# A change to a kernel

A Trainium2 kernel in raw Bass. Each change is traced through the code before it is run; then its result is given, and at the end why.

## The inputs

From the reference program:

~~~python
kernel_name = 'mk_flamingo_gated_d1_seqx_r4_e0b8fb'
~~~

The reference program's inputs, by name, type and shape:

~~~text
x: float32 [8, 512, 512]
ctx_2048: float32 [8, 1601, 512]
mask_BxS2_bk0: bool [8, 1601]
g_xattn: float32 [1]
g_ffn: float32 [1]
L0_ffn_w_gate: float32 [2048, 512]
L0_ffn_w_up: float32 [2048, 512]
L0_ffn_w_down: float32 [512, 2048]
~~~

## The kernel

This version passes the check below. Parts that the changes do not touch are left out, as marked.

~~~python
from contextlib import ExitStack
import concourse.bass as bass
from concourse import mybir
F32 = mybir.dt.float32
F32R = mybir.dt.float32r
BF16 = mybir.dt.bfloat16
I32 = mybir.dt.int32
U8 = mybir.dt.uint8
ALU = mybir.AluOpType
ACT = mybir.ActivationFunctionType
AX = mybir.AxisListType
NB = 8
NT = 4
T = NB * NT
D = 512
DC = D // 128
M = 1601
NS = 13
HEAD = M - 12 * 128
I = 2048
EPS = 1e-5
SCALE = float(D) ** -0.5
NEG = 1e30
MAGIC = 12582912.0
# ... lines 25 to 31 left out
class Queues:
# ... lines 33 to 36 left out
    def op(self, eng, fn, waits=(), inc=None, by=1):
        def run(e):
            for s, v in waits:
                if v > 0:
                    e.wait_ge(s.h, v)
            ins = fn(e)
            if inc is not None:
                ins.then_inc(inc.h, by)
        self.q[eng].append(run)
        if inc is not None:
            inc.n += by
    def plain(self, eng, fn):
        self.q[eng].append(fn)
    def begin(self, eng, j):
        def run(e):
            cm = e.If(self.live[eng] > j)
            cm.__enter__()
            self.open[eng].append(cm)
# ... lines 55 to 66 left out
def flamingo(nc, x, ctxt, mask, gx, gf, wg_d, wu_d, wd_d, ident_d, lower_d, slots_d, rows_d, out):
# ... lines 68 to 70 left out
    with ExitStack() as ctx:
        def sb(name, shape, dt):
            return ctx.enter_context(nc.sbuf_tensor(name, shape, dt))
        def sem(name):
            return Sem(ctx.enter_context(nc.semaphore(name)))
# ... lines 76 to 78 left out
        S = sb("S", [128, NS, 512], F32)
# ... lines 80 to 94 left out
        ident = sb("ident", [128, 128], F32)
        ones = sb("ones", [128, 128], F32)
        onesr = sb("onesr", [128, 2], F32R)
        mk = sb("mk", [104, 128], U8)
        fl = sb("fl", [104, 1], F32)
        slotc = sb("slotc", [128, NS], F32)
        mT = sb("mT", [128, NB, NS], F32)
        pf = sb("pf", [128, 2, NB, NS], F32)
        bias = sb("bias", [128, NB * NS], F32)
        rI = sb("rI", [1, NB * NS], I32)
        nI = sb("nI", [1, NB], I32)
# ... lines 106 to 112 stand in the diff
        nw = sb("nw", [128, 3, NT], F32)
        rst = sb("rst", [128, 3, NT], F32)
        nb = sb("nb", [128, 3, NT], F32)
        fo = sb("fo", [128, 2, NT], F32)
        wacc = sb("wacc", [128, 12], F32)
# ... lines 118 to 125 stand in the diff
        sg_ = sb("sg_", [128, T, 2], F32)
        hp = sb("hp", [128, T, 4], F32)
        hm = sb("hm", [128, T], F32)
        hs = sb("hs", [128, T], F32)
        hi = sb("hi", [128, T], F32)
        hf = sb("hf", [128, T], F32)
        magic = sb("magic", [128, 2], F32)
        tick = sb("tick", [128, 1], F32)
        P = ctx.enter_context(nc.psum_tensor("P", [128, 8, 512], F32))
        with ExitStack() as part:
            stw = part.enter_context(nc.sbuf_tensor("stw", [128, 2, 2048], F32))
            junk = part.enter_context(nc.sbuf_tensor("junk", [128, 2048], BF16))
        with ExitStack() as part:
            wd = part.enter_context(nc.sbuf_tensor("wd", [128, 16, D], BF16))
            hqT = part.enter_context(nc.sbuf_tensor("hqT", [128, 2, 16, 128], BF16))
        xTh, xTl = xT[:, 0], xT[:, 1]
# ... lines 142 to 148 stand in the diff
        mkf = Sf[0:104, 4736:4864]
        lower = Sf[0:104, 4864:5072]
# ... lines 151 to 156 stand in the diff
        c_in, c_mk0, c_mk, c_g = sem("c_in"), sem("c_mk0"), sem("c_mk"), sem("c_g")
        c_one = sem("c_one")
        c_v, c_pe = sem("c_v"), sem("c_pe")
# ... lines 160 to 166 stand in the diff
        s_kt, s_h, s_l = sem("s_kt"), sem("s_h"), sem("s_l")
        s_k1 = [sem(f"s_k1_{j}") for j in range(NS)]
        s_k2 = [sem(f"s_k2_{j}") for j in range(NS)]
        s_qk, s_ss, s_tt, s_mx = (sem(n) for n in ("s_qk", "s_ss", "s_tt", "s_mx"))
        s_bx, s_dg, s_bm = sem("s_bx"), sem("s_dg"), sem("s_bm")
        s_kc, s_kn, s_sub, s_ex, s_pc, s_p, s_pv = (
            sem(n) for n in ("s_kc", "s_kn", "s_sub", "s_ex", "s_pc", "s_p", "s_pv"))
        s_fi, s_fin, s_tk = sem("s_fi"), sem("s_fin"), sem("s_tk")
        b_v, b_xn, b_xi, b_xr, b_xq = (sem(n) for n in ("b_v", "b_xn", "b_xi", "b_xr", "b_xq"))
        b_xt = [sem(f"b_xt{i}") for i in range(2)]
        b_g, b_u, b_sg, b_hh, b_hp, b_hm, b_hr, b_hq = (
            sem(n) for n in ("b_g", "b_u", "b_sg", "b_hh", "b_hp", "b_hm", "b_hr", "b_hq"))
        b_ht = [sem(f"b_ht{i}") for i in range(2)]
        b_d, b_y = sem("b_d"), sem("b_y")
        s_out = [sem(f"s_out{b}") for b in range(NB)]
# ... lines 182 to 185 left out
        def load_x(b):
            waits = [(s_wq, 10)] if b == 2 else [(s_wq, 11)] if b == 3 else [(s_out[b - 4], 16 * NT)] if b >= 4 else []
            s = NT * b % RING
            op("sp", lambda e: e.dma_start(xr[:, s:s + NT, :], x_t[b]), waits=waits, inc=s_x[b], by=16)
        op("sp", lambda e: e.dma_start(ident[:, :], ident_d), inc=c_in, by=16)
        load_x(0)
        op("sp", lambda e: e.dma_start(lower[:, :], lower_d), inc=c_in, by=16)
        op("sp", lambda e: e.dma_start(slotc[:, :], slots_d), inc=c_in, by=16)
        op("sp", lambda e: e.dma_start(rowc[:, :], rows_d), inc=c_in, by=16)
        places = [stw[:, 0], stw[:, 1], h[:, 0], xr[:, 8:12, :].rearrange("p t d -> p (t d)"),
                  xr[:, 12:16, :].rearrange("p t d -> p (t d)"), h[:, 1]]
        def stage(k):
            return places[k % NW]
        def load_chunk(k):
            m, c = divmod(k, 4)
            dst = stage(k)
# ... lines 202 to 204 left out
            else:
                w = wd_d[128 * c:128 * c + 128, :]
            op("sp", lambda e: e.dma_start(dst, w), waits=[(s_wq, k - NW + 1)], inc=s_wl[k % NW], by=16)
        for k in range(NW):
            load_chunk(k)
# ... lines 210 to 229 stand in the diff
               waits=[(c_v, 3), (c_in, 64)], inc=c_pe)
            op("pe", lambda e: e.matmul(P[:, 5, 0:208], fb, lower[:, :], start=True, stop=True), inc=c_pe)
            op("pe", lambda e: e.matmul(P[:, 7, 0:2], ones[0:1, :], g2[:, :], start=True, stop=True),
               waits=[(c_g, 32)], inc=c_pe)
            op("act", lambda e: e.activation(tg[:, :], P[:, 7, 0:2], ACT.Tanh), waits=[(c_pe, 3)], inc=c_tg)
            op("act", lambda e: e.activation(onesr[:, :], ones[:, 0:2], ACT.Copy), waits=[(c_one, 1)], inc=c_tg)
            dv(lambda e: e.tensor_copy(mT[:, :, 0:12], P[:, TB, 0:96].rearrange("p (b c) -> p b c", b=NB)), [(c_pe, 1)])
            dv(lambda e: e.tensor_copy(mT[:, :, 12], P[:, TB, 96:104]))
            dv(lambda e: e.tensor_copy(pf[:, :, :, :], P[:, 5, 0:208].rearrange("p (a b c) -> p a b c", a=2, b=NB)),
               [(c_pe, 2)])
# ... lines 240 to 261 stand in the diff
                e.wait_ge(c_tab.h, 1)
                Q.live[eng] = e.value_load(nI[0:1, b:b + 1], min_val=0, max_val=NS)
            Q.plain(eng, run)
        def fill(eng, sems, count):
            def run(e):
                e.drain().then_inc(sems[0].h, count)
                for s in sems[1:]:
                    e.sem_inc(s.h, count)
            Q.plain(eng, run)
# ... lines 271 to 273 left out
        def stats_end(r, used):
# ... lines 275 to 291 left out
            pn(lambda e: e.tensor_tensor(a, rst[:, r, :], mv[:, r, :, 0], ALU.mult))
            pn(lambda e: e.tensor_scalar(nb[:, r, :], a, -1.0, None, ALU.mult), inc=s_rs)
# ... lines 294 to 299 left out
        def stats2(b, t):
            stats_tile(NT * b + t, [(s_fin, NT * b + t + 1)])
            if t == NT - 1:
                ln2[b] = stats_end(1 + b % 2, [(b_xn, NT * (b - 1))])
        def weight_abs(k):
            op("act", lambda e: e.activation(junk[:, :], stage(k), ACT.Abs, accum_out=wacc[:, k:k + 1]),
               waits=[(s_wl[k % NW], 16 * (k // NW + 1)), (s_ab, s_ab.n)], inc=s_ab)
        def weight_scale(m):
            op("dve", lambda e: e.tensor_reduce(wsum[:, m:m + 1], wacc[:, 4 * m:4 * m + 4], AX.X, ALU.add),
               waits=[(s_ab, 4 * m + 4)], inc=s_ws)
            op("pool", lambda e: e.partition_all_reduce(wtot[:, m:m + 1], wsum[:, m:m + 1], 128,
                                                        bass.bass_isa.ReduceOp.add),
               waits=[(s_ws, m + 1)], inc=s_wa)
# ... lines 313 to 338 stand in the diff
                dst = wd[:, :, 128 * c:128 * c + 128]
            op("sp", lambda e: e.dma_start_transpose(dst, w), waits=[(s_wq, k + 1)], inc=turned(k)[0], by=16)
            if k + NW < 12:
                load_chunk(k + NW)
        def turn_blocks(src, bank, waits):
            def tr(e):
                for c in range(DC):
                    ins = e.transpose(P[:, bank, 128 * c:128 * c + 128], src[:, 128 * c:128 * c + 128], ident[:, :])
                return ins
            op("pe", tr, waits=waits + [(c_in, 64)], inc=s_kt)
        def split(bank, dst_h, dst_l, waits):
            ps = P[:, bank, :].rearrange("p (c n) -> p c n", c=DC)
            op("act", lambda e: e.activation(dst_h, ps, ACT.Copy), waits=[(s_kt, s_h.n + 1)] + waits, inc=s_h)
            op("dve", lambda e: e.tensor_tensor(dst_l, ps, dst_h.bitcast(F32), ALU.subtract),
               waits=[(s_h, s_h.n)], inc=s_l)
        def query_norm(b, t):
# ... lines 355 to 363 stand in the diff
            def run(e):
                for s in sems[j:high]:
                    if b:
                        e.wait_ge(s.h, 16 * b)
                    e.sem_inc(s.h, 16)
            Q.plain("sp", run)
        def load_rows(b, j, waits, s):
            def run(e):
                e.wait_ge(c_tab.h, 1)
                for w, v in waits:
                    if v > 0:
                        e.wait_ge(w.h, v)
                row = e.value_load(rI[0:1, NS * b + j:NS * b + j + 1], min_val=0, max_val=NB * M - 128)
                e.dma_start(kr[:, j % KR, :], ctx_rows[bass.ds(row, 128), :]).then_inc(s.h, 16)
            Q.plain("sp", run)
        def loads(b, low, high, waits, sems):
            load_live("sp", b)
            def one(j):
                load_rows(b, j, waits(j), sems[j])
            def tail(eng, j):
                if j < high:
                    fill_loads(sems, b, j, high)
# ... lines 386 to 398 left out
        def scores(b):
            n0 = NS * b
# ... lines 401 to 403 left out
            def turn(j):
                if j == 0:
                    at["k"] = s_kt.n
                waits = [(s_k1[j], 16 * (b + 1)), (s_l, at["k"] + max(j - 1, 0)), (b_y, NT * (b - 2))]
# ... lines 408 to 410 left out
            def parts(j):
                split(KTB[j % 2], kTh[:, j % 2], kTl[:, j % 2], [(s_qk, n0 + j - 1) if j >= 2 else (s_pv, n0)])
            def qk(j):
                base = at["k"]
                def run(e):
                    k = 0
                    for c in range(DC):
                        for kk, xx in ((kTh, xTh), (kTh, xTl), (kTl, xTh)):
                            ins = e.matmul(P[:, ST[j % 2], :], kk[:, j % 2, c, :], xx[:, c, :],
                                           start=(k == 0), stop=(k == 3 * DC - 1))
                            k += 1
                    return ins
                op("pe", run, waits=[(s_l, base + j + 1), (s_ss, n0 + max(j - 1, 0)), (s_fi, s_fi.n)], inc=s_qk)
            def store(j):
# ... lines 425 to 453 stand in the diff
                    fill(eng, sems, NS - j)
            def body(j):
                turn(j)
# ... lines 457 to 465 stand in the diff
                for e_ in engines:
# ... lines 467 to 485 stand in the diff
            def room(j):
                return [(s_kn, n0 + j - KR + 1) if j >= KR else (s_kt, seen)]
            def keys(j):
                op("act", lambda e: e.activation(kh[:, j % 2, :], kr[:, j % KR, :], ACT.Copy),
                   waits=[(s_k2[j], 16 * (b + 1)), (s_pv, n0 + j - 1) if j >= 2 else (s_qk, n0 + NS)], inc=s_kc)
                op("pool", lambda e: e.tensor_tensor(kl[:, j % 2, :], kr[:, j % KR, :], kh[:, j % 2, :].bitcast(F32),
                                                     ALU.subtract),
                   waits=[(s_kc, n0 + j + 1)], inc=s_kn)
            def sub(j):
                op("dve", lambda e: e.tensor_tensor(S[:, j, :], S[:, j, :], P[:, TB, :], ALU.subtract),
                   waits=[(s_bm, b + 1), (s_ss, n0 + j + 1)], inc=s_sub)
            def exp(j):
                op("act", lambda e: e.activation(S[:, j, :], S[:, j, :], ACT.Exp),
                   waits=[(s_sub, n0 + j + 1)], inc=s_ex)
            def parts(j):
                op("dve", lambda e: e.tensor_copy(ph[:, j % 2, :], S[:, j, :]),
                   waits=[(s_ex, n0 + j + 1), (s_pv, n0 + max(j - 1, 0))], inc=s_pc)
                op("dve", lambda e: e.tensor_tensor(pl[:, j % 2, :], S[:, j, :], ph[:, j % 2, :].bitcast(F32),
                                                    ALU.subtract),
                   waits=[(s_pc, n0 + j + 1)], inc=s_p)
            def pv(j):
                n = b_hh.n
                free = [(b_hh, n - 1), (b_hh, n - 1), (b_sg, n), (b_hh, n)] if n and j == 0 else [None] * NT
                for t in range(NT):
                    def run(e, t=t):
                        a, z = ph[:, j % 2, 128 * t:128 * t + 128], pl[:, j % 2, 128 * t:128 * t + 128]
                        for k, (w, v) in enumerate(((a, kh), (a, kl), (z, kh))):
                            ins = e.matmul(P[:, O[t], :], w, v[:, j % 2, :], start=(j == 0 and k == 0), stop=(k == 2),
                                           skip_group_check=True)
                            if k != 1:
                                ins = e.matmul(P[:, SUM, 2 * t:2 * t + 2], w, onesr[:, :],
                                               start=(j == 0 and k == 0 and t == 0), stop=(k == 2),
                                               skip_group_check=True)
# ... lines 519 to 525 stand in the diff
                if eng == "pe":
                    pv(j - 1)
                if j < NS:
                    fill(eng, sems[eng], NS - j)
            def body(j):
# ... lines 531 to 535 left out
            def others():
# ... lines 537 to 541 left out
                for s in (s_sub, s_pc, s_p, s_ex, s_kc, s_kn, s_pv):
                    s.n = n0 + NS
            return (lambda: loads(b, 0, KR, room, s_k2), lambda: keys(0), lambda: sub(0), lambda: exp(0),
                    lambda: parts(0), others)
        def silu_table(b):
            op("act", lambda e: e.activation(tick[:, :], ones[:, 0:1], ACT.Silu), waits=[(s_tk, b)], inc=s_tk)
        def readout(b):
            op("dve", lambda e: e.reciprocal(fo[:, 0, :], P[:, SUM, 0:2 * NT].rearrange("p (t a) -> p t a", a=2)[:, :, 0]),
               waits=[(s_pv, NS * (b + 1)), (s_fin, NT * b)], inc=s_fi)
            op("dve", lambda e: e.tensor_scalar(fo[:, 1, :], fo[:, 0, :], vld[:, b:b + 1], None, ALU.mult),
               waits=[(s_fi, s_fi.n)], inc=s_fi)
            for t in range(NT):
                op("dve", lambda e, t=t: e.scalar_tensor_tensor(
                    tile(NT * b + t), P[:, O[t], :], fo[:, 1, t:t + 1], tile(NT * b + t), ALU.mult, ALU.add),
                   waits=[(s_fi, s_fi.n)] if t == 0 else [], inc=s_fin)
        def pre_norm(i):
            b, t = divmod(i, NT)
            r = 1 + b % 2
            op("act", lambda e: e.activation(xn[:, i % 2, :], tile(i), ACT.Identity, bias=nb[:, r, t:t + 1],
                                             scale=rst[:, r, t:t + 1]),
               waits=[(s_rs, ln2[b]), (b_xq, i - 1)], inc=b_xn)
        def pre_max(i):
            op("dve", lambda e: e.tensor_reduce(am[:, i:i + 1], xn[:, i % 2, :], AX.X, ALU.max,
                                                apply_absolute_value=True),
               waits=[(b_xn, i + 1)], inc=b_v)
# ... lines 567 to 578 stand in the diff
            op("sp", lambda e: e.dma_start_transpose(xqT[:, i % 2], xq[:, :]),
               waits=[(b_xq, i + 1), (b_u, 4 * (i - 1))], inc=b_xt[i % 2], by=16)
        def gate_up(i, q, fin=0, turned=0):
            n = 4 * i + q
            for w, bank, s, m in ((wg, n % 2, b_g, 0), (wu, 2 + n % 2, b_u, 1)):
                def run(e, w=w, bank=bank):
                    for c in range(DC):
                        ins = e.matmul(P[:, bank, :], xqT[:, i % 2, c, :], w[:, 4 * q:4 * q + 4, c, :],
                                       start=(c == 0), stop=(c == DC - 1))
                    return ins
                waits = [(b_xt[i % 2], 16 * (i // 2 + 1)), (s_fin, fin and fin + 2 * q + m + 1), (s_l, turned)] + all_turned(m)
                waits.append((b_sg, n - 1) if m == 0 else (b_hh, n - 1))
                op("pe", run, waits=waits, inc=s)
        def silu(i, q):
            n = 4 * i + q
            op("act", lambda e: e.activation(sg[:, n % 2, :], P[:, n % 2, :], ACT.Silu, scale=sg_[:, i, 0:1]),
               waits=[(b_g, n + 1), (b_hh, n - 1), (b_xi, 2 * i + 2)], inc=b_sg)
        def hidden(i, q):
            n = 4 * i + q
            op("dve", lambda e: e.scalar_tensor_tensor(h[:, i % 2, 512 * q:512 * q + 512], P[:, 2 + n % 2, :],
                                                       sg_[:, i, 1:2], sg[:, n % 2, :], ALU.mult, ALU.mult),
               waits=[(b_u, n + 1), (b_sg, n + 1), (b_hq, 2 * (i - 1)), (s_wq, 12 if i else 9)], inc=b_hh)
        def hid_max(i, q):
            op("dve", lambda e: e.tensor_reduce(hp[:, i, q:q + 1], h[:, i % 2, 512 * q:512 * q + 512], AX.X, ALU.max,
                                                apply_absolute_value=True),
               waits=[(b_hh, 4 * i + q + 1)], inc=b_hp)
        def hid_scale(i):
            op("dve", lambda e: e.tensor_reduce(hm[:, i:i + 1], hp[:, i, :], AX.X, ALU.max),
               waits=[(b_hp, 4 * i + 4)], inc=b_hm)
# ... lines 608 to 618 stand in the diff
               waits=[(b_hr, 2 * i + a + 1)] + ([(b_ht[(i - 1) % 2], 16 * ((i - 1) // 2 + 1))] if i else []), inc=b_hq)
            if a == 1:
                op("sp", lambda e: e.dma_start_transpose(hqT[:, i % 2], hq[:, :]),
                   waits=[(b_hq, 2 * i + 2), (b_d, i - 1), (s_ab, 12)], inc=b_ht[i % 2], by=16)
        def bank(i):
            return KTB[0] if i % NT == NT - 1 and i // NT + 2 < NB else DB
        def down(i):
            def run(e):
                for c in range(16):
                    ins = e.matmul(P[:, bank(i), :], hqT[:, i % 2, c, :], wd[:, c, :], start=(c == 0), stop=(c == 15))
                return ins
            op("pe", run, waits=[(b_ht[i % 2], 16 * (i // 2 + 1)), (b_y, i), (s_l, s_l.n) if bank(i) == KTB[0] else (s_sub, s_sub.n)] + all_turned(2), inc=b_d)
        def finish(i):
            op("dve", lambda e: e.scalar_tensor_tensor(tile(i), P[:, bank(i), :], hf[:, i:i + 1], tile(i), ALU.mult, ALU.add),
               waits=[(b_d, i + 1)], inc=b_y)
# ... lines 634 to 678 stand in the diff
        pre_cast(0)
        pre_norm(1)
# ... lines 681 to 686 stand in the diff
            live = i < T
            att = live and b < NB
            more = live and c < NB
            if att and t == 0:
                k_load, k_turn, k_parts, k_others = scores(b)
                k_load()
            if att and t == 1:
                v_load, v_keys, v_sub, v_exp, v_parts, v_others = values(b)
                v_load()
            for q in range(4):
                if live:
# ... lines 698 to 718 stand in the diff
                        hid_round(i - 1, 1)
                    elif q <= 2:
# ... lines 721 to 741 stand in the diff
                        stats2(b, 2 * q)
                        stats2(b, 2 * q + 1)
                    if more and (t, q) in ((2, 1), (3, 0), (3, 2)):
                        query_norm(c, 1 + ((2, 1), (3, 0), (3, 2)).index((t, q)))
                    if more and (t, q) in ((3, 0), (3, 2)):
# ... lines 747 to 777 stand in the diff
                load_x(g + 3)
        def end(e):
            for s in s_out:
                e.wait_ge(s.h, 16 * NT)
        Q.plain("sp", end)
        block = ctx.enter_context(nc.Block())
        def play(name):
            def run(e):
                for f in Q.q[name]:
                    f(e)
            return run
# ... lines 789 to 793 left out
def kernel(x, ctx_2048, mask_BxS2_bk0, g_xattn, g_ffn, L0_ffn_w_gate, L0_ffn_w_up, L0_ffn_w_down):
# ... lines 795 to 799 left out
    lower = np.zeros((104, 2, NB, NS), np.float32)
# ... lines 801 to 818 left out
~~~

## The check

Each version is built for the chip and then run in the instruction-level simulator with its race detector on. The run must end, and the outputs must be finite and agree with the reference within bounds. A version can fail by a data race, a semaphore race, a deadlock, NaN or inf, wrong values, a read of memory that it has not written, or a refusal by the build. The simulator fills memory that was never written with NaN and refuses most reads of bytes that still belong to an earlier tile.

## Change 1, to the kernel above

~~~diff
--- before.py
+++ after.py
@@ -106,7 +106,7 @@
         vld = sb("vld", [128, NB], F32)
         g2 = sb("g2", [1, 2], F32)
         tg = sb("tg", [128, 2], F32)
-        mx = sb("mx", [128, NB, NT, NS], F32)
+        mrun = sb("mrun", [128, 512], F32)
         bmx = sb("bmx", [128, NT], F32)
         bst = sb("bst", [128, NT, 6], F32)
         mv = sb("mv", [128, 3, NT, 2], F32)
@@ -118,8 +118,7 @@
         wsum = sb("wsum", [128, 3], F32)
         wtot = sb("wtot", [128, 3], F32)
         ws = sb("ws", [128, 3], F32)
-        thr = sb("thr", [128, 3, 2], F32)
-        cw = sb("cw", [128, 3], F32)
+        winv = sb("winv", [128, 3], F32)
         am = sb("am", [128, T], F32)
         xs = sb("xs", [128, T], F32)
         xi = sb("xi", [128, T], F32)
@@ -142,7 +141,7 @@
         kTh = kh[:, :, :].rearrange("p r (c n) -> p r c n", c=DC)
         kTl = kl[:, :, :].rearrange("p r (c n) -> p r c n", c=DC)
         Sf = S[:, :, :].rearrange("p a b -> p (a b)")
-        E = Sf[:, 0:NB * NS * NS].rearrange("p (b j c) -> p b j c", b=NB, j=NS)
+        E = Sf[0:1, 0:NB * NS * NS].rearrange("p (b j c) -> p b j c", b=NB, j=NS)
         EM = Sf[:, 1536:1536 + NB * NS * NS].rearrange("p (b j c) -> p b j c", b=NB, j=NS)
         ER = Sf[0:1, 3072:3072 + NB * NS * NS].rearrange("p (b j c) -> p b j c", b=NB, j=NS)
         fb = Sf[0:104, 4608:4736]
@@ -151,6 +150,7 @@
         rowc = Sf[0:1, 5072:5176]
         rS = Sf[0:1, 5176:5280]
         mS = Sf[:, 5280:5384]
+        pm = Sf[:, 5384:5488].rearrange("p (b c) -> p b c", b=NB)
         O = [0, 2, 1, 3]
         ST, TB, SUM, DB = [5, 7], 6, 7, 6
         QT, KTB = [5, 7], [4, 3]
@@ -160,7 +160,8 @@
         c_tab, c_tg = sem("c_tab"), sem("c_tg")
         s_x = [sem(f"s_x{b}") for b in range(NB)]
         s_wl = [sem(f"s_wl{c}") for c in range(NW)]
-        s_ab, s_ws, s_wa, s_wq, s_vw = (sem(n) for n in ("s_ab", "s_ws", "s_wa", "s_wq", "s_vw"))
+        s_ab, s_ws, s_wa, s_wr, s_wm, s_wq, s_vw = (
+            sem(n) for n in ("s_ab", "s_ws", "s_wa", "s_wr", "s_wm", "s_wq", "s_vw"))
         s_wt = [[sem(f"s_wt{m}{r}") for r in range(2)] for m in range(3)]
         s_st_, s_pn, s_rs = sem("s_st_"), sem("s_pn"), sem("s_rs")
         s_xn = sem("s_xn")
@@ -210,20 +211,20 @@
         load_x(1)
         op("pool", lambda e: e.memset(mk[:, :], 0), inc=c_mk0)
         op("pool", lambda e: e.memset(ones[:, :], 1.0), inc=c_one)
-        op("pool", lambda e: e.memset(mx[:, :, :, :], -3e38), inc=c_one)
         op("pool", lambda e: e.memset(magic[:, 0:1], MAGIC), inc=c_one)
         op("pool", lambda e: e.memset(magic[:, 1:2], -MAGIC), inc=c_one)
-        for b in range(NB):
-            op("act", lambda e, b=b: e.dma_start(
-                mk[12 * b:12 * b + 12, :], mask[b, HEAD:M].rearrange("(c m) -> c m", m=128)),
-               waits=[(c_mk0, 1)] if b == 0 else [], inc=c_mk, by=16)
+        op("act", lambda e: e.dma_start(mk[0:96, :],
+                                        mask[:, HEAD:M].rearrange("b (c m) -> b c m", m=128)),
+           waits=[(c_mk0, 1)], inc=c_mk, by=16)
         op("act", lambda e: e.dma_start(mk[96:104, 0:HEAD], mask[:, 0:HEAD]), inc=c_mk, by=16)
         op("act", lambda e: e.dma_start(g2[:, 0:1], gx.rearrange("(a n) -> a n", a=1)), inc=c_g, by=16)
         op("act", lambda e: e.dma_start(g2[:, 1:2], gf.rearrange("(a n) -> a n", a=1)), inc=c_g, by=16)
+        def slots(p):
+            return slotc[0:p, :].unsqueeze(1).unsqueeze(3).broadcast_to([p, NB, NS, NS])
         def tables():
             def dv(fn, waits=()):
                 op("dve", fn, waits=list(waits) + [(c_v, c_v.n)], inc=c_v)
-            dv(lambda e: e.tensor_copy(mkf[:, :], mk[:, :]), [(c_mk, 144)])
+            dv(lambda e: e.tensor_copy(mkf[:, :], mk[:, :]), [(c_mk, 32)])
             dv(lambda e: e.tensor_reduce(fl[:, :], mkf[:, :], AX.X, ALU.max))
             dv(lambda e: e.tensor_scalar(fb, ones[0:104, :], fl[:, 0:1], None, ALU.mult), [(c_one, 1)])
             op("pe", lambda e: e.transpose(P[:, TB, 0:104], mkf[:, :], ident[0:104, 0:104]),
@@ -240,22 +241,15 @@
             dv(lambda e: e.tensor_scalar(vld[:, :], pf[:, 0, :, 12], 1.0, tg[:, 0:1], ALU.min, ALU.mult), [(c_tg, 1)])
             dv(lambda e: e.tensor_copy(nI[:, :], pf[0:1, 0, :, 12]))
             dv(lambda e: e.tensor_tensor(pf[:, 0], pf[:, 0], pf[:, 1], ALU.mult))
-            for b in range(NB):
-                op("dve", lambda e, b=b: e.tensor_tensor(
-                    E[:, b], pf[:, 0, b, :].unsqueeze(1).broadcast_to([128, NS, NS]),
-                    slotc[:, :].unsqueeze(2).broadcast_to([128, NS, NS]), ALU.is_equal),
-                   waits=[(c_v, c_v.n)] if b == 0 else [], inc=c_v)
-            for b in range(NB):
-                op("dve", lambda e, b=b: e.tensor_tensor(
-                    EM[:, b], E[:, b], mT[:, b, :].unsqueeze(1).broadcast_to([128, NS, NS]), ALU.mult),
-                   waits=[(c_v, c_v.n)] if b == 0 else [], inc=c_v)
-            for b in range(NB):
-                op("dve", lambda e, b=b: e.tensor_tensor(
-                    ER[:, b], E[0:1, b],
-                    rowc[:, NS * b:NS * b + NS].unsqueeze(1).broadcast_to([1, NS, NS]), ALU.mult), inc=c_v)
+            dv(lambda e: e.tensor_tensor(pm, pf[:, 0], mT[:, :, :], ALU.mult))
+            dv(lambda e: e.tensor_tensor(EM, pm.unsqueeze(2).broadcast_to([128, NB, NS, NS]), slots(128), ALU.is_equal))
             dv(lambda e: e.tensor_reduce(mS[:, :], EM.rearrange("p b j c -> p (b j) c"), AX.X, ALU.add))
+            dv(lambda e: e.tensor_scalar(bias[:, :], mS[:, :], 1.0, NEG, ALU.subtract, ALU.mult))
+            dv(lambda e: e.tensor_tensor(E, pf[0:1, 0].unsqueeze(2).broadcast_to([1, NB, NS, NS]), slots(1),
+                                         ALU.is_equal))
+            dv(lambda e: e.tensor_tensor(ER, E, rowc.rearrange("p (b c) -> p b c", b=NB).unsqueeze(2)
+                                         .broadcast_to([1, NB, NS, NS]), ALU.mult))
             dv(lambda e: e.tensor_reduce(rS[:, :], ER.rearrange("p b j c -> p (b j) c"), AX.X, ALU.add))
-            dv(lambda e: e.tensor_scalar(bias[:, :], mS[:, :], 1.0, NEG, ALU.subtract, ALU.mult))
             op("dve", lambda e: e.tensor_copy(rI[:, :], rS[:, :]), waits=[(c_v, c_v.n)], inc=c_tab)
         def load_live(eng, b):
             def run(e):
@@ -313,26 +307,25 @@
         def weight_thresholds(m):
             op("dve", lambda e: e.tensor_scalar(ws[:, m:m + 1], wtot[:, m:m + 1], 2.0 ** -20, EPS, ALU.mult, ALU.add),
                waits=[(s_wa, m + 1)], inc=s_vw)
-            op("dve", lambda e: e.tensor_scalar(thr[:, m, 0:1], ws[:, m:m + 1], 0.5, None, ALU.mult),
-               waits=[(s_vw, s_vw.n)], inc=s_vw)
-            op("dve", lambda e: e.tensor_scalar(thr[:, m, 1:2], ws[:, m:m + 1], -0.5, None, ALU.mult), inc=s_vw)
-            if m < 2:
-                op("dve", lambda e: e.tensor_scalar(cw[:, m:m + 1], ws[:, m:m + 1], -1.0, None, ALU.mult), inc=s_vw)
-            else:
-                op("dve", lambda e: e.tensor_scalar(cw[:, m:m + 1], ws[:, m:m + 1], tg[:, 1:2], -1.0, ALU.mult, ALU.mult),
-                   waits=[(c_tg, 1)], inc=s_vw)
+            op("dve", lambda e: e.reciprocal(winv[:, m:m + 1], ws[:, m:m + 1]), waits=[(s_vw, s_vw.n)], inc=s_vw)
+            if m == 2:
+                op("dve", lambda e: e.tensor_scalar(ws[:, 2:3], ws[:, 2:3], tg[:, 1:2], None, ALU.mult),
+                   waits=[(c_tg, 1), (s_vw, s_vw.n)], inc=s_vw)
         def turned(k):
             m, c = divmod(k, 4)
             return s_wt[m][c % 2], 16 * (c // 2 + 1)
         def all_turned(m):
             return [turned(4 * m + 2), turned(4 * m + 3)]
+        def weight_round(k):
+            op("act", lambda e: e.activation(stage(k), stage(k), ACT.Identity, bias=magic[:, 0:1],
+                                             scale=winv[:, k // 4:k // 4 + 1]),
+               waits=[(s_vw, s_vw.n), (c_one, 3), (s_ab, k + 1)], inc=s_wr)
         def weight_quant(k):
             m, c = divmod(k, 4)
             w = wqn[:, k % 2, :]
-            op("dve", lambda e: e.tensor_scalar(w, stage(k), thr[:, m, 0:1], None, ALU.is_gt),
-               waits=[(s_vw, s_vw.n)] + ([turned(k - 2)] if k >= 2 else []), inc=s_vw)
-            op("dve", lambda e: e.scalar_tensor_tensor(w, stage(k), thr[:, m, 1:2], w, ALU.is_lt, ALU.subtract),
-               waits=[(s_vw, s_vw.n)], inc=s_wq)
+            op("dve", lambda e: e.tensor_scalar(w, stage(k), MAGIC, -1.0, ALU.subtract, ALU.max),
+               waits=[(s_wr, k + 1)] + ([turned(k - 2)] if k >= 2 else []), inc=s_wm)
+            op("dve", lambda e: e.tensor_scalar(w, w, 1.0, None, ALU.min), waits=[(s_wm, k + 1)], inc=s_wq)
             if m < 2:
                 dst = (wg, wu)[m][:, 4 * c:4 * c + 4].rearrange("p t c i -> p (t c) i")
             else:
@@ -355,9 +348,9 @@
             op("act", lambda e: e.activation(xa[:, :], tile(NT * b + t), ACT.Identity, bias=nb[:, 0, t:t + 1],
                                              scale=rst[:, 0, t:t + 1]),
                waits=[(s_rs, ln1[b]), (s_kt, s_kt.n)], inc=s_xn)
-        def query_turn(b, t):
+        def query_turn(b, t, fi=0):
             turn_blocks(xa[:, :], QT[t % 2], [(s_xn, s_xn.n), (s_l, s_kt.n - 1 if t else s_kt.n), (s_ss, NS * b),
-                                              (s_fi, 2 * b if t % 2 else 0)])
+                                              (s_fi, fi)])
         def query_split(b, t):
             split(QT[t % 2], xTh[:, :, 128 * t:128 * t + 128], xTl[:, :, 128 * t:128 * t + 128], [(s_qk, NS * b)])
         def fill_loads(sems, b, j, high):
@@ -425,29 +418,21 @@
                 op("act", lambda e: e.activation(S[:, j, :], P[:, ST[j % 2], :], ACT.Identity,
                                                  bias=bias[:, n0 + j:n0 + j + 1], scale=SCALE),
                    waits=[(s_qk, n0 + j + 1), (s_p, n0), (c_tab, 1)], inc=s_ss)
-            def tr(j):
-                def run(e):
-                    for t in range(NT):
-                        ins = e.transpose(P[:, TB, 128 * t:128 * t + 128], S[:, j, 128 * t:128 * t + 128], ident[:, :])
-                    return ins
-                op("pe", run, waits=[(s_ss, n0 + j + 1), (s_mx, n0 + j), (s_sub, n0), (b_y, b_d.n)], inc=s_tt)
             def peak(j):
-                op("dve", lambda e: e.tensor_reduce(mx[:, b, :, j], P[:, TB, :].rearrange("p (t m) -> p t m", t=NT),
-                                                    AX.X, ALU.max),
-                   waits=[(s_tt, n0 + j + 1), (c_one, 2)], inc=s_mx)
+                if j == 0:
+                    op("dve", lambda e: e.tensor_copy(mrun[:, :], S[:, 0, :]),
+                       waits=[(s_ss, n0 + 1), (s_tt, b)], inc=s_mx)
+                else:
+                    op("dve", lambda e: e.tensor_tensor(mrun[:, :], mrun[:, :], S[:, j, :], ALU.max),
+                       waits=[(s_ss, n0 + j + 1), (s_mx, n0 + j)], inc=s_mx)
             def tail(eng, j):
                 if eng == "pe":
                     qk(j - 1)
-                    if j >= 2:
-                        tr(j - 2)
-                    tr(j - 1)
-                    sems = [s_kt, s_qk, s_tt]
+                    sems = [s_kt, s_qk]
                 elif eng == "act":
                     store(j - 1)
                     sems = [s_h, s_ss]
                 elif eng == "dve":
-                    if j >= 2:
-                        peak(j - 2)
                     peak(j - 1)
                     sems = [s_l, s_mx]
                 if j < NS:
@@ -457,9 +442,7 @@
                 parts(j)
                 qk(j - 1)
                 store(j - 1)
-                if j >= 2:
-                    tr(j - 2)
-                    peak(j - 2)
+                peak(j - 1)
             def others():
                 loads(b, KR, NS, room, s_k1)
                 engines = ("pe", "act", "dve")
@@ -467,19 +450,25 @@
                     load_live(e_, b)
                 nest(engines, body, tail)
                 s_kt.n = s_h.n = s_l.n = at["k"] + NS
-                for s in (s_qk, s_ss, s_tt, s_mx):
+                for s in (s_qk, s_ss, s_mx):
                     s.n = n0 + NS
             return lambda: loads(b, 0, KR, room, s_k1), lambda: turn(0), lambda: parts(0), others
         def peaks(b):
-            op("dve", lambda e: e.tensor_reduce(bmx[:, :], mx[:, b, :, :], AX.X, ALU.max),
-               waits=[(s_mx, NS * (b + 1)), (s_dg, b)], inc=s_bx)
+            def tr(e):
+                for t in range(NT):
+                    ins = e.transpose(P[:, TB, 128 * t:128 * t + 128], mrun[:, 128 * t:128 * t + 128], ident[:, :])
+                return ins
+            op("pe", tr, waits=[(s_mx, NS * (b + 1)), (s_sub, NS * b), (b_y, b_d.n)], inc=s_tt)
+        def peaks_find(b):
+            op("dve", lambda e: e.tensor_reduce(bmx[:, :], P[:, TB, :].rearrange("p (t m) -> p t m", t=NT),
+                                                AX.X, ALU.max), waits=[(s_tt, b + 1), (s_dg, b)], inc=s_bx)
             op("pool", lambda e: e.tensor_tensor(dg[:, :, :], ident[:, :].unsqueeze(1).broadcast_to([128, NT, 128]),
                                                  bmx[:, :].unsqueeze(2).broadcast_to([128, NT, 128]), ALU.mult),
                waits=[(s_bx, b + 1), (s_bm, b), (c_in, 64)], inc=s_dg)
         def peaks_spread(b):
             op("pe", lambda e: e.matmul(P[:, TB, :], ones[:, :], dg[:, :, :].rearrange("p t n -> p (t n)"),
                                         start=True, stop=True),
-               waits=[(s_dg, b + 1), (c_one, 1), (b_y, b_d.n)], inc=s_bm)
+               waits=[(s_dg, b + 1), (c_one, 1)], inc=s_bm)
         def values(b):
             n0 = NS * b
             seen = s_kt.n
@@ -519,7 +508,7 @@
                         return ins
                     waits = [free[t]] if free[t] else []
                     if t == 0:
-                        waits += [(s_p, n0 + j + 1), (s_kn, n0 + j + 1), (s_fin, NT * b), (s_ss, n0 + NS), (c_tg, 2)]
+                        waits += [(s_p, n0 + j + 1), (s_kn, n0 + j + 1), (s_fin, NT * b), (s_ss, n0 + NS), (c_tg, 2), (s_l, s_l.n)]
                     op("pe", run, waits=waits, inc=s_pv if t == NT - 1 else None)
             def tail(eng, j):
                 sems = {"dve": [s_sub, s_pc, s_p], "act": [s_kc, s_ex], "pool": [s_kn], "pe": [s_pv]}
@@ -567,12 +556,12 @@
             op("dve", lambda e: e.tensor_scalar(xs[:, i:i + 1], am[:, i:i + 1], 1.0 / 127.0, EPS, ALU.mult, ALU.add),
                waits=[(b_v, b_v.n)], inc=b_v)
             op("dve", lambda e: e.reciprocal(xi[:, i:i + 1], xs[:, i:i + 1]), waits=[(b_v, b_v.n)], inc=b_xi)
-            op("dve", lambda e: e.tensor_scalar(sg_[:, i, :], cw[:, 0:2], xs[:, i:i + 1], None, ALU.mult),
+            op("dve", lambda e: e.tensor_scalar(sg_[:, i, :], ws[:, 0:2], xs[:, i:i + 1], None, ALU.mult),
                waits=[(s_vw, s_vw.n)], inc=b_xi)
         def pre_round(i):
             op("act", lambda e: e.activation(xn[:, i % 2, :], xn[:, i % 2, :], ACT.Identity, bias=magic[:, 0:1],
                                              scale=xi[:, i:i + 1]),
-               waits=[(b_xi, 2 * i + 2), (c_one, 4)], inc=b_xr)
+               waits=[(b_xi, 2 * i + 2), (c_one, 3)], inc=b_xr)
         def pre_cast(i):
             op("dve", lambda e: e.tensor_scalar(xq[:, :], xn[:, i % 2, :], MAGIC, None, ALU.subtract),
                waits=[(b_xr, i + 1)] + ([(b_xt[(i - 1) % 2], 16 * ((i - 1) // 2 + 1))] if i else []), inc=b_xq)
@@ -608,11 +597,11 @@
             op("dve", lambda e: e.tensor_scalar(hs[:, i:i + 1], hm[:, i:i + 1], 1.0 / 127.0, EPS, ALU.mult, ALU.add),
                waits=[(b_hm, b_hm.n)], inc=b_hm)
             op("dve", lambda e: e.reciprocal(hi[:, i:i + 1], hs[:, i:i + 1]), waits=[(b_hm, b_hm.n)], inc=b_hm)
-            op("dve", lambda e: e.tensor_scalar(hf[:, i:i + 1], hs[:, i:i + 1], cw[:, 2:3], None, ALU.mult), inc=b_hm)
+            op("dve", lambda e: e.tensor_scalar(hf[:, i:i + 1], hs[:, i:i + 1], ws[:, 2:3], None, ALU.mult), inc=b_hm)
         def hid_round(i, a):
             v = h[:, i % 2, 1024 * a:1024 * a + 1024]
             op("act", lambda e: e.activation(v, v, ACT.Identity, bias=magic[:, 0:1], scale=hi[:, i:i + 1]),
-               waits=[(b_hm, 4 * i + 4), (c_one, 4)], inc=b_hr)
+               waits=[(b_hm, 4 * i + 4), (c_one, 3)], inc=b_hr)
         def hid_cast(i, a):
             op("act", lambda e: e.activation(hq[:, 1024 * a:1024 * a + 1024], h[:, i % 2, 1024 * a:1024 * a + 1024],
                                              ACT.Identity, bias=magic[:, 1:2]),
@@ -634,45 +623,57 @@
             op("sp", lambda e: e.dma_start(out_t[i], tile(i)), waits=[(b_y, i + 1)], inc=s_out[i // NT], by=16)
         for t in range(NT):
             stats1(0, t)
+        tables()
         for t in range(NT):
             query_norm(0, t)
             query_turn(0, t)
+            weight_abs(t)
             query_split(0, t)
-        tables()
-        for k in range(4):
-            weight_abs(k)
         weight_scale(0)
         k_load, k_turn, k_parts, k_others = scores(0)
         k_load()
         k_turn()
         k_parts()
+        weight_thresholds(0)
+        for k in (0, 1):
+            weight_round(k)
+            weight_quant(k)
         k_others()
-        weight_thresholds(0)
-        weight_quant(0)
-        weight_quant(1)
         weight_abs(4)
         weight_abs(5)
-        peaks(0)
-        peaks_spread(0)
-        for step in values(0):
-            step()
-        weight_quant(2)
-        weight_quant(3)
-        silu_table(0)
-        for k in (6, 7):
-            weight_abs(k)
-        weight_scale(1)
-        readout(0)
-        for t in range(NT):
-            stats2(0, t)
         for t in range(NT):
             stats1(1, t)
-        weight_thresholds(1)
+        peaks(0)
+        peaks_find(0)
+        for k in (2, 3):
+            weight_round(k)
+            weight_quant(k)
+        peaks_spread(0)
         for t in range(NT):
-            weight_quant(4 + t)
             query_norm(1, t)
             query_turn(1, t)
             query_split(1, t)
+        v_load, v_keys, v_sub, v_exp, v_parts, v_others = values(0)
+        v_load()
+        v_keys()
+        v_sub()
+        v_exp()
+        v_parts()
+        weight_abs(6)
+        weight_abs(7)
+        weight_scale(1)
+        v_others()
+        silu_table(0)
+        readout(0)
+        weight_thresholds(1)
+        for k in (4, 5):
+            weight_round(k)
+            weight_quant(k)
+        for t in range(NT):
+            stats2(0, t)
+        for k in (6, 7):
+            weight_round(k)
+            weight_quant(k)
         pre_norm(0)
         pre_max(0)
         pre_round(0)
@@ -681,6 +682,9 @@
         for k in range(8, 12):
             weight_abs(k)
         weight_scale(2)
+        weight_thresholds(2)
+        weight_round(8)
+        weight_quant(8)
         for i in range(T + 2):
             g, t = divmod(i, NT)
             b, c = g + 1, g + 2
@@ -698,21 +702,23 @@
                     gate_up(i, q, NT * b if att and t == 2 and q < 2 else 0, s_l.n if att and (t, q) == (1, 1) else 0)
                 if att and (t, q) == (0, 0):
                     k_turn()
+                if att and (t, q) == (1, 0):
+                    peaks(b)
                 if att and (t, q) == (1, 2):
                     peaks_spread(b)
                 if more and (t, q) in ((2, 3), (3, 1), (3, 3)):
-                    query_turn(c, 1 + ((2, 3), (3, 1), (3, 3)).index((t, q)))
+                    query_turn(c, 1 + ((2, 3), (3, 1), (3, 3)).index((t, q)), 2 * c)
                 if live:
                     silu(i, q)
-                if i == 0:
-                    if q == 0:
-                        weight_thresholds(2)
+                if i == 0 and q:
+                    weight_round(8 + q)
                     weight_quant(8 + q)
-                    if 1 <= q <= 2:
+                    if q <= 2:
                         load_x(1 + q)
                 if live:
                     hidden(i, q)
-                if i + 1 < T and q == 1:
+                fresh = att and t == 3
+                if i + 1 < T and q == 1 + fresh:
                     pre_round(i + 1)
                 if 1 <= i <= T:
                     if q == 0:
@@ -721,21 +727,25 @@
                         hid_cast(i - 1, q - 1)
                 if live and q:
                     hid_max(i, q - 1)
-                if i + 1 < T:
-                    if q == 0:
-                        pre_max(i + 1)
+                if fresh and q == 0:
+                    pre_norm(i + 1)
+                if i + 1 < T and q == fresh:
+                    pre_max(i + 1)
                 if i >= 3 and q == 1 and late:
                     finish(i - 3)
-                if i + 1 < T and q == 1:
+                if i + 1 < T and q == 1 + fresh:
                     pre_cast(i + 1)
+                if more and (t, q) == (2, 0):
+                    query_split(c, 0)
                 if att:
                     if (t, q) == (0, 1):
                         k_parts()
                     if more and t == (g == 0):
                         stats1(c, q)
                     if (t, q) == (1, 0):
-                        peaks(b)
                         v_keys()
+                    if (t, q) == (1, 1):
+                        peaks_find(b)
                     if (t, q) == (1, 3):
                         v_sub()
                     if t == 2 and q < 2:
@@ -747,31 +757,27 @@
                         query_split(c, 1 + q // 2)
             if i >= 2:
                 down(i - 2)
+            if att and t == 1:
+                if more:
+                    query_norm(c, 0)
+                v_exp()
+                v_parts()
+                v_others()
+                if more:
+                    query_turn(c, 0)
+                silu_table(b)
+                readout(b)
             if live:
-                if att and t == 1:
-                    v_exp()
-                    v_parts()
                 hid_max(i, 3)
                 hid_scale(i)
-                if i + 2 < T and not (att and t == 1):
+                hid_round(i, 0)
+                if i + 2 < T and not (att and t == 2):
                     pre_norm(i + 2)
-                hid_round(i, 0)
             late = not (att and t == 0) and i < T + 1
             if i >= 2 and not late:
                 finish(i - 2)
             if att and t == 0:
                 k_others()
-            if att and t == 1:
-                pre_norm(i + 2)
-                if more:
-                    query_norm(c, 0)
-                v_others()
-                if more:
-                    query_turn(c, 0)
-                readout(b)
-                silu_table(b)
-                if more:
-                    query_split(c, 0)
             if more and t == 3:
                 query_split(c, 3)
             if t == 2 and g >= 1 and g + 3 < NB:
~~~

### Trace

1. Hunks in order.
 - `mx` becomes `mrun` [128,512].
 - `thr` and `cw` become `winv`.
 - `E` narrows to partition 0, and `pm` is added at Sf 5384:5488.
 - Semaphores `s_wr` and `s_wm` are added.
 - The `mx` memset goes, so `c_one` ends at 3. The mask DMAs merge, so `c_mk` ends at 32.
 - `tables` uses whole-batch `is_equal` and multiplies.
 - The weight path becomes round, subtract, clip, with its sign turned.
 - `query_turn` gains `fi`.
 - The per-slot PE transposes are replaced by a running max, with one transpose in `peaks` and a reduce in `peaks_find` (bank 6).
 - `pv` gains `(s_l, s_l.n)`.
 - `ws` replaces `cw`, and `(c_one, 4)` becomes 3.
 - The prologue is reordered (`tables()` now before the queries), and the main loop is reordered.

2. Space. `mx` held 8*4*13*4 = 1664 bytes and `mrun` holds 2048. `thr` and `cw` held 36 bytes and `winv` holds 12. Net growth is 360 bytes per partition, and no total can be formed from the printed lines. `pm` ends at 5488 of the 6656 elements of `Sf`, clear of `mS`, which ends at 5384.

3. `c_one` and `c_mk`. The increments are ones 1, magic column 0 2, magic column 1 3, and the printed waits ask for 1 or 3. Two mask DMAs give 16+16 = 32, and `mkf` waits for 32. The merged source is [8,12,128] against a [96,128] destination: 12288 elements each, in the order 12*b+c. The Trainium skill's DMA page sizes k from both sides' slowest dims (8 and 96), so sides split differently are not unusual. Whether the builder wants equal shapes is not printed.

4. Table values. Is `EM` still the same? Before: (pf0 == slot) * mT. Now pf0*mT == slot. With a mask bit 0 the product is 0, and slots must exclude 0 because dead chunks already carried pf0 = 0. With bit 1 it is unchanged. The operands have three free dims, and the Vector page on scalar operands names three 3-D patterns for tensor_tensor. Each step waits for `c_v.n`, so `rS`, `bias` and `rI` are ordered.

5. Weight path. `weight_round(k)` computes stage*winv + MAGIC in place after `(s_ab, k + 1)`. `weight_quant` waits `(s_wr, k + 1)`, writes w, waits `(s_wm, k + 1)`, clips, and increments `s_wq`. The result is +q with scale +ws, where it was -q with -ws. For m = 2, `winv` is formed before `ws[:, 2:3]` is scaled, and `(s_vw, s_vw.n)` separates them. Reload of place k%6 waits for `s_wq` k+1, after all accesses of the place. k = 8 writes `wd` over `stw` only at s_wq 9, so chunks 6 and 7 are finished. `load_x(2)` waits for 10 and follows the queued quant 9, so SP does not block ahead of its producer.

6. Running max. b=0, j=0: the copy waits s_ss 1, s_tt 0 and makes s_mx 1. j=6 waits s_ss 7, s_mx 6. j=12 waits 13 and 12 and makes 13. On an early exit at j, `fill` adds 13-j to `s_mx`. For b=1, j=0 waits s_tt 1, so the old transpose has finished reading `mrun`. Unused slots no longer need the -3e38 seed because they never enter the max.

7. Bank 6. `peaks` waits s_mx 13(b+1), s_sub 13b and `(b_y, b_d.n)`. `peaks_find` waits s_tt b+1. `peaks_spread` waits s_dg b+1, which lies behind s_bx b+1. No `down` is recorded between (1,0) and (1,2). The `down(i-2)` at the end of t = 1 goes to bank 4, since (i-2)%4 is 3 while g < 7. That keeps it off the spread peaks.

8. Bank 7 between `query_turn(1, 1)` and `pv(0)`. The prologue now turns block 1 before the values pass. `query_turn(1,t)` waits s_ss 13, so score reads are over. The new `(s_l, s_l.n)` in `pv` covers the splits' reads. In the loop, `fi = 2 * c` equals the two `s_fi` increments of each readout 0 to b. Both directions are held.

9. `tables()` now precedes `query_turn(0, t)`. `QT = [5, 7]`, and the tables use both banks. PE order is: transpose into bank 6, `matmul(P[:, 5, 0:208], fb, ...)` (c_pe 2), `matmul(P[:, 7, 0:2], ...)` (c_pe 3), then `query_turn(0, 0)` writing all 512 columns of bank 5. The reader of bank 5 is `dv(lambda e: e.tensor_copy(pf[:, :, :, :], P[:, 5, 0:208]...` on the Vector engine, which increments `c_v` to 6. What makes PE wait for it?

10. Waits of `query_turn(0, 0)`: `(s_xn, 1)`, `(s_l, 0)`, `(s_ss, 0)`, `(s_fi, 0)` and `(c_in, 64)`. `op` skips a value of 0. So only s_xn and c_in remain. s_xn 1 comes from `query_norm(0, 0)` on the Scalar queue, waiting `(s_rs, ln1[0])`. `stats1(0, t)` was recorded before `tables()`, so that statistic cannot depend on the pf copy. The Scalar compute instructions ahead are Tanh, waiting c_pe 3, and the `onesr` copy, waiting c_one 1; neither they nor the mask and gate DMAs queued before them wait for `c_v`. PE itself waits for c_v 3 only, which is the `fb` write.

11. So the chain from c_pe 2 forks: Vector does two mT copies and then reads bank 5, while Scalar does Tanh and xa and PE overwrites bank 5. No edge joins them. In the old order, the queries came first: the Vector splits preceded c_v 3, which PE awaited, and the next writers of bank 5 lay behind key splits queued after the tables. Moving the block removed that protection. The PSUM page says an overlapping TensorE write and Vector read in one bank and quadrant is a collision, and asks for a semaphore guard by bank.

12. Bank 7 for comparison: the Tanh read is on Scalar, ahead of `query_norm(0, 1)`, whose s_xn 2 gates `query_turn(0, 1)`. The strict FIFO of that engine helps there. `query_turn(0, 2)` waits s_l 1, a Vector split behind all the tables, so it is guarded. Only the first turn is exposed.

13. Remaining loop. After t = 2, `pre_norm(i + 2)` is skipped and `fresh` supplies `pre_norm(i + 1)` at (3,0), max at q 1, round and cast at q 2, so counts stay in sequence. `query_split(c, 0)` at (2,0) follows its turn and precedes `query_turn(c, 1)` at (2,3). No deadlock appears.

14. Weighing. The unguarded pair is the Vector read of `P[:, 5, 0:208]` into `pf` against the PE write in `query_turn(0, 0)`. It sits in the prologue, independent of data. Timing may let the copy finish first, which would spare the values, but a detector based on ordering should report it. The shape question of the mask DMA ranks below. The expected first failure is a data race on PSUM bank 5.

Verdict before the run: it fails with a data race (chance of passing: 14 in 100).

### Result

The version failed with a data race.

~~~text
PsumBankConflict: PSUM bank conflict (core 0): PE WRITE(P) and the earlier DVE READ(P) both use PSUM bank 5, partitions 0-31, and nothing orders them: the earlier instruction is DVE instruction #14 and engine PE is only synchronized with DVE instructions through #11.
Prior Instruction I-12021 : DVE TensorCopy wait:S[c_v]>=5 out=[dt.float32@pf_set:[[208, 128], [1, 208]]] in=[dt.float32@P_set+2560:[[4096, 128], [1, 208]]]  update:S[c_v]++1
Current Instruction I-17096 :  PE Matmult wait:S[c_in]>=64 out=[dt.float32@P_set+2560:[[4096, 128], [1, 128]]] in=[dt.float32@ident_set:[[128, 128], [1, 128]], dt.float32@xa_set:[[512, 128], [1, 128]]] start_tensor_calc=True stop_tensor_calc=True is_transpose=True tile_size=(128, 128) tile_position=(0, 0) 
~~~

## Trying a fix

Steps 9 to 11 found this fault. The prior instruction, DVE #14, is the copy into `pf`: it waits `c_v` 5 and makes 6. PE knows DVE only through #11, by `(c_v, 3)`. `query_turn(0, 0)` needs `(c_v, 6)`; keeping the new order, its wait list is the smallest place.

~~~diff
--- before.py
+++ after.py
@@ -351,5 +351,5 @@
         def query_turn(b, t, fi=0):
             turn_blocks(xa[:, :], QT[t % 2], [(s_xn, s_xn.n), (s_l, s_kt.n - 1 if t else s_kt.n), (s_ss, NS * b),
-                                              (s_fi, fi)])
+                                              (s_fi, fi), (c_v, 6)])
         def query_split(b, t):
             split(QT[t % 2], xTh[:, :, 128 * t:128 * t + 128], xTl[:, :, 128 * t:128 * t + 128], [(s_qk, NS * b)])
~~~

The copies into `mkf`, `fl`, `fb`, `mT` twice and `pf` make `c_v` 6, so PE now starts the turn after the bank 5 read. Those six need only `c_pe` 1 and 2, queued earlier on PE, so no cycle arises. Later `c_v` increments are chained behind the sixth, and later turns find the wait already met. Bank 7 is guarded by the Scalar queue and `s_xn` 2. A hidden fault in the long reordering is the remaining risk. Chance of passing: 77 in 100.

The patched version passed the check.

The pass confirms that the wait removes the reported race and that nothing hidden behind it fails the check; the patched version was not run on a chip. It cures the fault; the overlap of the first turn with the `pf` copy, which it ends, was the race itself. The wait could be given to `query_turn(0, 0)` alone, since later turns find it met. The forecast's "need only `c_pe` 1 and 2" is false: the `mkf` copy also waits `(c_mk, 32)` and `fb` waits `(c_one, 1)`.

## Why change 1 failed

The deciding rule, from the message and the Trainium skill's PSUM page, is that a TensorE write and a Vector read of one bank and quadrant need an ordering edge. Before the change, the Vector queue and the key splits recorded after `tables()` kept bank 5's next writer behind the copy.

On a chip (not run), an overlap raises `PSUM_COLLISION` and can give wrong data. A turn that lands before the copy puts query values into `pf`, hence into `nI`, `rI` and `vld`.

The trace in hindsight. The forecast before the first run was right. Steps 9 to 11 decided it, and they hold. Recounted: the copy raises `c_v` to 6, growth is 360 bytes, and `fi` = 2 * c matches the readouts. The patched version keeps the merged mask DMA, so the shape doubt of step 3 is settled for build and simulator. The broadcast `is_equal` operands of step 4, with three free dims, also build. Step 4's claim that slots exclude 0 rested on left-out lines; the pass supports it only for these inputs.

To carry over. When a block that borrows PSUM banks is moved earlier, take, for each access of the block to a bank, the next access to the same bank and quadrant from another engine in the new order. Check that its waits, with the zero ones dropped, or earlier waits in its queue, put it after the block's access, directly or through other engines' queues.
